# A change to a kernel

A Trainium2 kernel in Tile for eight cores. Each change is traced through the code before it is run; then its result is given, and at the end why.

## The kernel

This version passes the check below.

~~~python
import concourse.bass as bass
import concourse.tile as tile
from concourse import mybir
BF = mybir.dt.bfloat16
F32 = mybir.dt.float32
ACT = mybir.ActivationFunctionType
OP = mybir.AluOpType
GROUPS = [list(range(8))]
EPS_LN = 1e-5
EPS_RMS = 1e-6
NT = 16
PIECES = [[2, 3, 4, 5, 6, 7], [8, 9, 10, 11, 12, 13, 14, 15], [0, 1]]
CHUNKS = [1, 2, 3, 4, 5, 6, 7, 0]
def input_shard_spec():
    cores = ("core_a", "core_b", "hbm")
    return {
        "L0_attn_Wq": (None, cores),
        "L0_attn_Wk": (None, ("core_a", "core_b")),
        "L0_attn_Wv": (None, ("core_a", "core_b")),
    }
def kernel(tc, ins, outs):
    nc = tc.nc
    x = ins["L0_attn_x"]
    out = outs[0]
    from contextlib import ExitStack
    with ExitStack() as ctx:
        const = ctx.enter_context(tc.sbuf_pool(name="const", bufs=1))
        work = ctx.enter_context(tc.sbuf_pool(name="work", bufs=2))
        pwork = ctx.enter_context(tc.sbuf_pool(name="pwork", bufs=4))
        psS = ctx.enter_context(tc.psum_pool(name="psS", bufs=2))
        psO = ctx.enter_context(tc.psum_pool(name="psO", bufs=1))
        psM = ctx.enter_context(tc.psum_pool(name="psM", bufs=2))
        x_sb = const.tile([128, NT, 256], BF, name="x_sb")
        xv = x[0].rearrange("(t p) c -> p t c", p=128)
        nc.sync.dma_start(x_sb[:, 0:2, :], xv[:, 0:2, :])
        wqkv = const.tile([128, 2, 4, 128], BF, name="wqkv")
        nc.scalar.dma_start(wqkv[:, :, 0:2, :], ins["L0_attn_Wq"].rearrange("(c p) (h d) -> p c h d", p=128, d=128))
        nc.sync.dma_start(x_sb[:, 2:4, :], xv[:, 2:4, :])
        nc.scalar.dma_start(wqkv[:, :, 2, :], ins["L0_attn_Wk"].rearrange("(c p) d -> p c d", p=128))
        nc.scalar.dma_start(wqkv[:, :, 3, :], ins["L0_attn_Wv"].rearrange("(c p) d -> p c d", p=128))
        gvec = const.tile([128, 2], BF, name="gvec")
        nc.gpsimd.dma_start(gvec[:, 0:1], ins["L0_attn_gq"].rearrange("(p o) -> p o", o=1))
        nc.gpsimd.dma_start(gvec[:, 1:2], ins["L0_attn_gk"].rearrange("(p o) -> p o", o=1))
        for a, b in ((4, 8), (8, 12), (12, 16)):
            nc.sync.dma_start(x_sb[:, a:b, :], xv[:, a:b, :])
        sv = const.tile([128, 2, 6], BF, name="sv")
        nc.gpsimd.memset(sv[:], 0.0)
        graw = const.tile([128, 6, 256], BF, name="graw")
        uraw = const.tile([128, 6, 256], BF, name="uraw")
        draw = const.tile([128, 2, 768], BF, name="draw")
        dsv = const.tile([128, 2], BF, name="dsv")
        for w, dst, k in (("gate", graw, 0), ("up", uraw, 1)):
            nc.gpsimd.memset(dst[64:128, 5, :], 0.0)
            W = ins[f"L0_ffn_{w}_w"]
            nc.sync.dma_start(dst[:, 0:5, :], W[0:640, :].rearrange("(t p) c -> p t c", p=128))
            nc.sync.dma_start(dst[0:64, 5, :], W[640:704, :])
            s = ins[f"L0_ffn_{w}_s"]
            nc.gpsimd.dma_start(sv[:, k, 0:5], s[0:640].rearrange("(t p) -> p t", p=128))
            nc.gpsimd.dma_start(sv[0:64, k, 5:6], s[640:704].rearrange("(p o) -> p o", o=1))
        nc.gpsimd.memset(draw[:, :, 704:768], 0.0)
        nc.sync.dma_start(draw[:, :, 0:704], ins["L0_ffn_down_w"].rearrange("(c p) i -> p c i", p=128))
        nc.gpsimd.dma_start(dsv[:], ins["L0_ffn_down_s"].rearrange("(c p) -> p c", p=128))
        wo = const.tile([128, 16, 256], BF, name="wo")
        nc.sync.dma_start(wo[:], ins["L0_attn_Wo"].rearrange("(k p) c -> p k c", p=128))
        pid = nc.sync.partition_id()
        xown = []
        for i, tiles in enumerate(PIECES):
            xo = const.tile([16 * len(tiles), 256], BF, name=f"xown{i}")
            for k, t in enumerate(tiles):
                nc.sync.dma_start(xo[16 * k : 16 * k + 16, :], x[0, bass.ds(pid * 16 + t * 128, 16), :])
            xown.append(xo)
        ident = const.tile([128, 128], BF, name="ident")
        nc.gpsimd.memset(ident[:], 0.0)
        nc.gpsimd.affine_select(out=ident[:], in_=ident[:], compare_op=OP.not_equal, fill=1.0, base=0,
                                pattern=[[-1, 128]], channel_multiplier=1)
        mhalf = const.tile([128, 4], F32, name="mhalf")
        nc.gpsimd.memset(mhalf[:], -0.5)
        g2 = const.tile([128, 1], F32, name="g2")
        nc.vector.tensor_tensor(g2[:], gvec[:, 0:1], gvec[:, 1:2], OP.mult)
        qT = const.tile([128, 2, 2048], BF, name="qT")
        kT = const.tile([128, 2048], BF, name="kT")
        qkv = const.tile([128, NT, 4, 130], BF, name="qkv")
        nc.gpsimd.memset(qkv[:, :, 3, 128:129], 1.0)
        def prep(u):
            xc = work.tile([128, 2, 256], BF, name="xc")
            mv = work.tile([128, 2, 2], F32, name="mv")
            e1 = work.tile([128, 2], F32, name="e1")
            r4 = work.tile([128, 2, 4], F32, name="r4")
            ss = work.tile([128, 2, 4], F32, name="ss")
            for i in range(2):
                t = 2 * u + i
                st = work.tile([128, 6], F32, name="st", bufs=4)
                nc.vector.bn_stats(st[:], x_sb[:, t, :])
                nc.vector.bn_aggr(mv[:, i, :], st[:])
                nc.vector.tensor_scalar(xc[:, i, :], x_sb[:, t, :], mv[:, i, 0:1], None, OP.subtract)
            nc.vector.tensor_scalar(e1[:], mv[:, :, 1], EPS_LN, EPS_RMS, OP.add, OP.mult)
            nc.vector.tensor_scalar(ss[:, :, 3], mv[:, :, 1], EPS_LN, None, OP.add)
            xtp = psM.tile([128, 2, 256], BF, name="m")
            for c in range(2):
                for i in range(2):
                    nc.tensor.transpose(xtp[:, c, 128 * i : 128 * i + 128], xc[:, i, 128 * c : 128 * c + 128], ident[:])
            xT = work.tile([128, 2, 256], BF, name="xT")
            nc.vector.tensor_copy(xT[:], xtp[:])
            for i in range(2):
                t = 2 * u + i
                qp = psM.tile([128, 4, 128], F32, name="m")
                for c in range(2):
                    nc.tensor.matmul(qp[:], lhsT=xT[:, c, 128 * i : 128 * i + 128], rhs=wqkv[:, c], start=c == 0, stop=c == 1)
                for j in range(3):
                    junk = work.tile([128, 128], BF, name="junk")
                    nc.scalar.activation(junk[:], qp[:, j, :], ACT.Square, scale=128.0 ** -0.5, accum_out=ss[:, i, j : j + 1])
                nc.vector.tensor_scalar(ss[:, i, 0:3], ss[:, i, 0:3], e1[:, i : i + 1], None, OP.add)
                nc.gpsimd.tensor_tensor(r4[:, i, :], ss[:, i, :], mhalf[:], OP.pow)
                nc.vector.tensor_tensor(qkv[:, t, :, 0:128], qp[:], r4[:, i, :].unsqueeze(2).to_broadcast([128, 4, 128]), OP.mult)
            tp = psM.tile([128, 3, 256], BF, name="m")
            for j in range(3):
                for i in range(2):
                    nc.tensor.transpose(tp[:, j, 128 * i : 128 * i + 128], qkv[:, 2 * u + i, j, 0:128], ident[:])
            nc.vector.tensor_copy(qT[:, :, 256 * u : 256 * u + 256], tp[:, 0:2, :])
            nc.vector.tensor_scalar(kT[:, 256 * u : 256 * u + 256], tp[:, 2, :], g2[:], None, OP.mult)
        osb = [const.tile([128, len(t), 256], BF, name=f"osb{i}") for i, t in enumerate(PIECES)]
        where = {t: (i, k) for i, ts in enumerate(PIECES) for k, t in enumerate(ts)}
        def att(c):
            op = psO.tile([128, 2, 512], F32, name="o")
            q0 = 256 * c
            pend = []
            def pv(p, pt):
                for j in range(2):
                    kt = 2 * p + j
                    base = 512 * j
                    qts = [1] if (p == c and j == 1) else [0, 1]
                    for h in range(2):
                        for qt in qts:
                            if len(qts) == 1:
                                l = pt[:, base + 128 * h : base + 128 * h + 128]
                            else:
                                l = pt[:, base + 256 * h + 128 * qt : base + 256 * h + 128 * qt + 128]
                            last = 2 * c + qt
                            nc.tensor.matmul(op[:, qt, 129 * h : 129 * h + 129], lhsT=l, rhs=qkv[:, kt, 3, 0:129],
                                             start=kt == 0 and h == 0, stop=kt == last and h == 1, skip_group_check=True)
            for p in range(c + 1):
                s = psS.tile([128, 1024], F32, name="s")
                pt = pwork.tile([128, 1024], BF, name="pt")
                for j in range(2):
                    kt = 2 * p + j
                    lk = kT[:, 128 * kt : 128 * kt + 128]
                    if p == c and j == 1:
                        nc.tensor.matmul(s[:, 512:768].rearrange("p (h q) -> p h q", h=2), lhsT=lk,
                                         rhs=qT[:, :, q0 + 128 : q0 + 256], start=True, stop=True)
                    else:
                        nc.tensor.matmul(s[:, 512 * j : 512 * j + 512].rearrange("p (h q) -> p h q", h=2), lhsT=lk,
                                         rhs=qT[:, :, q0 : q0 + 256], start=True, stop=True)
                n = 768 if p == c else 1024
                nc.scalar.activation(pt[:, 0:n], s[:, 0:n], ACT.Exp, scale=128.0 ** -0.5)
                if p == c:
                    d0 = pt[:, 0:512].rearrange("p (h q) -> p h q", h=2)[:, :, 0:128]
                    d1 = pt[:, 512:768].rearrange("p (h q) -> p h q", h=2)
                    for d in (d0, d1):
                        nc.gpsimd.affine_select(out=d, in_=d, compare_op=OP.is_ge, fill=0.0, base=0,
                                                pattern=[[0, 2], [1, 128]], channel_multiplier=-1)
                pend.append((p, pt))
                if len(pend) > 1:
                    pv(*pend.pop(0))
            for e in pend:
                pv(*e)
            r = work.tile([128, 2, 2], F32, name="r")
            ov = op[:, :, 0:258].rearrange("p t (h e) -> p t h e", h=2)
            nc.vector.reciprocal(r[:], ov[:, :, :, 128])
            i, k = where[2 * c]
            dst = osb[i][:, k : k + 2, :].rearrange("p t (h d) -> p t h d", h=2)
            nc.vector.tensor_tensor(dst, ov[:, :, :, 0:128], r[:].unsqueeze(3).to_broadcast([128, 2, 2, 128]), OP.mult)
        rcv = [const.tile([16 * len(t), 8, 256], BF, name=f"rcv{i}") for i, t in enumerate(PIECES)]
        fin = [const.tile([128, len(t), 256], BF, name=f"fin{i}") for i, t in enumerate(PIECES)]
        def exchange(i):
            with tc.collective(replica_groups=GROUPS, shared_outs=[rcv[i][:]], sems=1) as cc:
                inc = cc.remote_dma_broadcast_einops(rcv[i][:], osb[i][:], remote_sem=cc.sems[0],
                                                     rearrange="R (S a) t c -> S (t a) R c")
                cc.wait_inc(cc.sems[0], inc, acquire=[rcv[i][:]])
        gT = const.tile([128, 2, 768], BF, name="gT")
        uT = const.tile([128, 2, 768], BF, name="uT")
        dT = const.tile([128, 6, 256], BF, name="dT")
        def weights():
            for k, (raw, T) in enumerate(((graw, gT), (uraw, uT))):
                for t in range(6):
                    nc.gpsimd.tensor_scalar(raw[:, t, :], raw[:, t, :], sv[:, k, t : t + 1], None, OP.mult)
                for c in range(2):
                    ps = psM.tile([128, 768], BF, name="m")
                    for t in range(6):
                        nc.tensor.transpose(ps[:, 128 * t : 128 * t + 128], raw[:, t, 128 * c : 128 * c + 128], ident[:])
                    nc.scalar.copy(T[:, c, :], ps[:])
            for c in range(2):
                nc.gpsimd.tensor_scalar(draw[:, c, :], draw[:, c, :], dsv[:, c : c + 1], None, OP.mult)
                ps = psM.tile([128, 768], BF, name="m")
                for t in range(6):
                    nc.tensor.transpose(ps[:, 128 * t : 128 * t + 128], draw[:, c, 128 * t : 128 * t + 128], ident[:])
                nc.vector.tensor_copy(dT[:, :, 128 * c : 128 * c + 128], ps[:].rearrange("p (t h) -> p t h", t=6))
        def post(i):
            n = 16 * len(PIECES[i])
            oT = work.tile([128, 16, n], BF, name=f"oT{i}", bufs=1)
            for half in range(2):
                ps = psM.tile([128, 8, n], BF, name="m")
                for k in range(8):
                    kk = 8 * half + k
                    nc.tensor.transpose(ps[:, k, :], rcv[i][:, kk // 2, 128 * (kk % 2) : 128 * (kk % 2) + 128], ident[0:n, 0:n])
                nc.vector.tensor_copy(oT[:, 8 * half : 8 * half + 8, :], ps[:])
            yp = psM.tile([n, 256], F32, name="m")
            for k in range(16):
                nc.tensor.matmul(yp[:], lhsT=oT[:, k, :], rhs=wo[:, k, :], start=k == 0, stop=k == 15)
            x2 = work.tile([n, 256], F32, name=f"x2{i}", bufs=1)
            nc.vector.tensor_tensor(x2[:], yp[:], xown[i][:], OP.add)
            st = work.tile([n, 6], F32, name="st2")
            m2 = work.tile([n, 2], F32, name="m2")
            r2 = work.tile([n, 1], F32, name="r2")
            nc.vector.bn_stats(st[:], x2[:])
            nc.vector.bn_aggr(m2[:], st[:])
            nc.vector.tensor_scalar(r2[:], m2[:, 1:2], EPS_LN, None, OP.add)
            nc.gpsimd.tensor_tensor(r2[:], r2[:], mhalf[0:n, 0:1], OP.pow)
            xn = work.tile([n, 256], BF, name=f"xn2{i}", bufs=1)
            nc.vector.tensor_scalar(xn[:], x2[:], m2[:, 0:1], r2[:], OP.subtract, OP.mult)
            ps = psM.tile([128, 2, n], BF, name="m")
            for c in range(2):
                nc.tensor.transpose(ps[:, c, :], xn[:, 128 * c : 128 * c + 128], ident[0:n, 0:n])
            xnT = work.tile([128, 2, n], BF, name=f"xnT{i}", bufs=1)
            nc.vector.tensor_copy(xnT[:], ps[:])
            hT = work.tile([128, 6, n], BF, name=f"hT{i}", bufs=1)
            for lo, hi in ((0, 3), (3, 6)):
                gp = psM.tile([128, 3, n], F32, name="m")
                up = psM.tile([128, 3, n], F32, name="m")
                for T, ps in ((gT, gp), (uT, up)):
                    for t in range(lo, hi):
                        for c in range(2):
                            nc.tensor.matmul(ps[:, t - lo, :], lhsT=T[:, c, 128 * t : 128 * t + 128], rhs=xnT[:, c, :],
                                             start=c == 0, stop=c == 1)
                th = work.tile([128, 3, n], F32, name=f"th{i}", bufs=2)
                nc.scalar.activation(th[:], gp[:], ACT.Tanh, scale=0.5)
                a = work.tile([128, 3, n], F32, name=f"a{i}", bufs=2)
                nc.vector.scalar_tensor_tensor(a[:], th[:], 1.0, gp[:], OP.add, OP.mult)
                nc.vector.scalar_tensor_tensor(hT[:, lo:hi, :], a[:], 0.5, up[:], OP.mult, OP.mult)
            dp = psM.tile([n, 256], F32, name="m")
            for t in range(6):
                nc.tensor.matmul(dp[:], lhsT=hT[:, t, :], rhs=dT[:, t, :], start=t == 0, stop=t == 5)
            y = work.tile([n, 256], BF, name=f"y{i}", bufs=1)
            nc.vector.tensor_tensor(y[:], dp[:], x2[:], OP.add)
            with tc.collective(replica_groups=GROUPS, shared_outs=[fin[i][:]], sems=1) as cc:
                inc = cc.remote_dma_broadcast_einops(fin[i][:], y[:], remote_sem=cc.sems[0],
                                                     repeat="R (t a) c -> S (R a) t c", sizes={"a": 16})
                cc.wait_inc(cc.sems[0], inc, acquire=[fin[i][:]])
            t0, t1 = PIECES[i][0], PIECES[i][-1] + 1
            nc.sync.dma_start(out[0].rearrange("(t p) c -> p t c", p=128)[:, t0:t1, :], fin[i][:])
        prep(0)
        done = 1
        for c in CHUNKS:
            while done <= c:
                prep(done)
                done += 1
            if c == 3:
                weights()
            att(c)
            if c == 3:
                exchange(0)
            if c == 6:
                post(0)
            if c == 7:
                exchange(1)
        exchange(2)
        post(1)
        post(2)
~~~

## The check

Each version is built for the chip and then run in the instruction-level simulator with its race detector on. The run must end, and the outputs must be finite and agree with the reference within bounds. A version can fail by a data race, a semaphore race, a deadlock, NaN or inf, wrong values, a read of memory that it has not written, or a refusal by the build. The simulator fills memory that was never written with NaN and refuses most reads of bytes that still belong to an earlier tile. Tile gives a tile its slot at its first write; tiles of one tag take their slots in the order in which the code first writes them, while other ready work may be reordered; a deadlock over slots is found when the kernel is built.

## Change 1, to the kernel above

~~~diff
--- before.py
+++ after.py
@@ -1,3 +1,4 @@
+from contextlib import ExitStack
 import concourse.bass as bass
 import concourse.tile as tile
 from concourse import mybir
@@ -5,11 +6,12 @@
 F32 = mybir.dt.float32
 ACT = mybir.ActivationFunctionType
 OP = mybir.AluOpType
+ET = mybir.EngineType
 GROUPS = [list(range(8))]
 EPS_LN = 1e-5
 EPS_RMS = 1e-6
 NT = 16
-PIECES = [[2, 3, 4, 5, 6, 7], [8, 9, 10, 11, 12, 13, 14, 15], [0, 1]]
+PIECES = [[2, 3, 4, 5, 6, 7], [8, 9, 10, 11, 12, 13], [14, 15, 0, 1]]
 CHUNKS = [1, 2, 3, 4, 5, 6, 7, 0]
 def input_shard_spec():
     cores = ("core_a", "core_b", "hbm")
@@ -22,14 +24,13 @@
     nc = tc.nc
     x = ins["L0_attn_x"]
     out = outs[0]
-    from contextlib import ExitStack
     with ExitStack() as ctx:
         const = ctx.enter_context(tc.sbuf_pool(name="const", bufs=1))
-        work = ctx.enter_context(tc.sbuf_pool(name="work", bufs=2))
-        pwork = ctx.enter_context(tc.sbuf_pool(name="pwork", bufs=4))
-        psS = ctx.enter_context(tc.psum_pool(name="psS", bufs=2))
+        work = ctx.enter_context(tc.sbuf_pool(name="work", bufs=3))
+        pwork = ctx.enter_context(tc.sbuf_pool(name="pwork", bufs=6))
+        psS = ctx.enter_context(tc.psum_pool(name="psS", bufs=3))
         psO = ctx.enter_context(tc.psum_pool(name="psO", bufs=1))
-        psM = ctx.enter_context(tc.psum_pool(name="psM", bufs=2))
+        psM = ctx.enter_context(tc.psum_pool(name="psM", bufs=3))
         x_sb = const.tile([128, NT, 256], BF, name="x_sb")
         xv = x[0].rearrange("(t p) c -> p t c", p=128)
         nc.sync.dma_start(x_sb[:, 0:2, :], xv[:, 0:2, :])
@@ -43,23 +44,22 @@
         nc.gpsimd.dma_start(gvec[:, 1:2], ins["L0_attn_gk"].rearrange("(p o) -> p o", o=1))
         for a, b in ((4, 8), (8, 12), (12, 16)):
             nc.sync.dma_start(x_sb[:, a:b, :], xv[:, a:b, :])
-        sv = const.tile([128, 2, 6], BF, name="sv")
-        nc.gpsimd.memset(sv[:], 0.0)
         graw = const.tile([128, 6, 256], BF, name="graw")
         uraw = const.tile([128, 6, 256], BF, name="uraw")
         draw = const.tile([128, 2, 768], BF, name="draw")
-        dsv = const.tile([128, 2], BF, name="dsv")
-        for w, dst, k in (("gate", graw, 0), ("up", uraw, 1)):
+        grow = const.tile([128, 768], BF, name="grow")
+        urow = const.tile([128, 768], BF, name="urow")
+        drow = const.tile([128, 256], BF, name="drow")
+        for w, dst, row in (("gate", graw, grow), ("up", uraw, urow)):
             nc.gpsimd.memset(dst[64:128, 5, :], 0.0)
+            nc.gpsimd.memset(row[:, 704:768], 0.0)
             W = ins[f"L0_ffn_{w}_w"]
             nc.sync.dma_start(dst[:, 0:5, :], W[0:640, :].rearrange("(t p) c -> p t c", p=128))
             nc.sync.dma_start(dst[0:64, 5, :], W[640:704, :])
-            s = ins[f"L0_ffn_{w}_s"]
-            nc.gpsimd.dma_start(sv[:, k, 0:5], s[0:640].rearrange("(t p) -> p t", p=128))
-            nc.gpsimd.dma_start(sv[0:64, k, 5:6], s[640:704].rearrange("(p o) -> p o", o=1))
+            nc.sync.dma_start(row[:, 0:704], ins[f"L0_ffn_{w}_s"][:].unsqueeze(0).to_broadcast([128, 704]))
         nc.gpsimd.memset(draw[:, :, 704:768], 0.0)
         nc.sync.dma_start(draw[:, :, 0:704], ins["L0_ffn_down_w"].rearrange("(c p) i -> p c i", p=128))
-        nc.gpsimd.dma_start(dsv[:], ins["L0_ffn_down_s"].rearrange("(c p) -> p c", p=128))
+        nc.sync.dma_start(drow[:], ins["L0_ffn_down_s"][:].unsqueeze(0).to_broadcast([128, 256]))
         wo = const.tile([128, 16, 256], BF, name="wo")
         nc.sync.dma_start(wo[:], ins["L0_attn_Wo"].rearrange("(k p) c -> p k c", p=128))
         pid = nc.sync.partition_id()
@@ -76,12 +76,13 @@
         mhalf = const.tile([128, 4], F32, name="mhalf")
         nc.gpsimd.memset(mhalf[:], -0.5)
         g2 = const.tile([128, 1], F32, name="g2")
-        nc.vector.tensor_tensor(g2[:], gvec[:, 0:1], gvec[:, 1:2], OP.mult)
-        qT = const.tile([128, 2, 2048], BF, name="qT")
-        kT = const.tile([128, 2048], BF, name="kT")
-        qkv = const.tile([128, NT, 4, 130], BF, name="qkv")
-        nc.gpsimd.memset(qkv[:, :, 3, 128:129], 1.0)
+        qT = [const.tile([128, 2, 256], BF, name=f"qT{u}") for u in range(8)]
+        kT = [const.tile([128, 256], BF, name=f"kT{u}") for u in range(8)]
+        qkv = [const.tile([128, 4, 130], BF, name=f"qkv{t}") for t in range(NT)]
+        for t in range(NT):
+            nc.gpsimd.memset(qkv[t][:, 3, 128:129], 1.0)
         def prep(u):
+            early = u < 3
             xc = work.tile([128, 2, 256], BF, name="xc")
             mv = work.tile([128, 2, 2], F32, name="mv")
             e1 = work.tile([128, 2], F32, name="e1")
@@ -95,15 +96,23 @@
                 nc.vector.tensor_scalar(xc[:, i, :], x_sb[:, t, :], mv[:, i, 0:1], None, OP.subtract)
             nc.vector.tensor_scalar(e1[:], mv[:, :, 1], EPS_LN, EPS_RMS, OP.add, OP.mult)
             nc.vector.tensor_scalar(ss[:, :, 3], mv[:, :, 1], EPS_LN, None, OP.add)
+            if u == 0:
+                nc.vector.tensor_tensor(g2[:], gvec[:, 0:1], gvec[:, 1:2], OP.mult)
+            yield
             xtp = psM.tile([128, 2, 256], BF, name="m")
-            for c in range(2):
-                for i in range(2):
+            for i in range(2):
+                for c in range(2):
                     nc.tensor.transpose(xtp[:, c, 128 * i : 128 * i + 128], xc[:, i, 128 * c : 128 * c + 128], ident[:])
             xT = work.tile([128, 2, 256], BF, name="xT")
-            nc.vector.tensor_copy(xT[:], xtp[:])
-            for i in range(2):
-                t = 2 * u + i
+            if early:
+                nc.scalar.copy(xT[:], xtp[:])
+            else:
+                nc.vector.tensor_copy(xT[:], xtp[:])
+            yield
+            qps = []
+            for i in range(2):
                 qp = psM.tile([128, 4, 128], F32, name="m")
+                qps.append(qp)
                 for c in range(2):
                     nc.tensor.matmul(qp[:], lhsT=xT[:, c, 128 * i : 128 * i + 128], rhs=wqkv[:, c], start=c == 0, stop=c == 1)
                 for j in range(3):
@@ -111,64 +120,54 @@
                     nc.scalar.activation(junk[:], qp[:, j, :], ACT.Square, scale=128.0 ** -0.5, accum_out=ss[:, i, j : j + 1])
                 nc.vector.tensor_scalar(ss[:, i, 0:3], ss[:, i, 0:3], e1[:, i : i + 1], None, OP.add)
                 nc.gpsimd.tensor_tensor(r4[:, i, :], ss[:, i, :], mhalf[:], OP.pow)
-                nc.vector.tensor_tensor(qkv[:, t, :, 0:128], qp[:], r4[:, i, :].unsqueeze(2).to_broadcast([128, 4, 128]), OP.mult)
+                yield
+            for i in range(2):
+                nc.vector.tensor_tensor(qkv[2 * u + i][:, :, 0:128], qps[i][:],
+                                        r4[:, i, :].unsqueeze(2).to_broadcast([128, 4, 128]), OP.mult)
+            yield
             tp = psM.tile([128, 3, 256], BF, name="m")
-            for j in range(3):
-                for i in range(2):
-                    nc.tensor.transpose(tp[:, j, 128 * i : 128 * i + 128], qkv[:, 2 * u + i, j, 0:128], ident[:])
-            nc.vector.tensor_copy(qT[:, :, 256 * u : 256 * u + 256], tp[:, 0:2, :])
-            nc.vector.tensor_scalar(kT[:, 256 * u : 256 * u + 256], tp[:, 2, :], g2[:], None, OP.mult)
+            for i in range(2):
+                for j in range(3):
+                    nc.tensor.transpose(tp[:, j, 128 * i : 128 * i + 128], qkv[2 * u + i][:, j, 0:128], ident[:])
+            if early:
+                nc.scalar.copy(qT[u][:], tp[:, 0:2, :])
+            else:
+                nc.vector.tensor_copy(qT[u][:], tp[:, 0:2, :])
+            nc.vector.tensor_scalar(kT[u][:], tp[:, 2, :], g2[:], None, OP.mult)
+            yield
         osb = [const.tile([128, len(t), 256], BF, name=f"osb{i}") for i, t in enumerate(PIECES)]
         where = {t: (i, k) for i, ts in enumerate(PIECES) for k, t in enumerate(ts)}
-        def att(c):
-            op = psO.tile([128, 2, 512], F32, name="o")
-            q0 = 256 * c
-            pend = []
-            def pv(p, pt):
-                for j in range(2):
-                    kt = 2 * p + j
-                    base = 512 * j
-                    qts = [1] if (p == c and j == 1) else [0, 1]
-                    for h in range(2):
-                        for qt in qts:
-                            if len(qts) == 1:
-                                l = pt[:, base + 128 * h : base + 128 * h + 128]
-                            else:
-                                l = pt[:, base + 256 * h + 128 * qt : base + 256 * h + 128 * qt + 128]
-                            last = 2 * c + qt
-                            nc.tensor.matmul(op[:, qt, 129 * h : 129 * h + 129], lhsT=l, rhs=qkv[:, kt, 3, 0:129],
-                                             start=kt == 0 and h == 0, stop=kt == last and h == 1, skip_group_check=True)
-            for p in range(c + 1):
-                s = psS.tile([128, 1024], F32, name="s")
-                pt = pwork.tile([128, 1024], BF, name="pt")
-                for j in range(2):
-                    kt = 2 * p + j
-                    lk = kT[:, 128 * kt : 128 * kt + 128]
-                    if p == c and j == 1:
-                        nc.tensor.matmul(s[:, 512:768].rearrange("p (h q) -> p h q", h=2), lhsT=lk,
-                                         rhs=qT[:, :, q0 + 128 : q0 + 256], start=True, stop=True)
-                    else:
-                        nc.tensor.matmul(s[:, 512 * j : 512 * j + 512].rearrange("p (h q) -> p h q", h=2), lhsT=lk,
-                                         rhs=qT[:, :, q0 : q0 + 256], start=True, stop=True)
-                n = 768 if p == c else 1024
-                nc.scalar.activation(pt[:, 0:n], s[:, 0:n], ACT.Exp, scale=128.0 ** -0.5)
-                if p == c:
-                    d0 = pt[:, 0:512].rearrange("p (h q) -> p h q", h=2)[:, :, 0:128]
-                    d1 = pt[:, 512:768].rearrange("p (h q) -> p h q", h=2)
-                    for d in (d0, d1):
-                        nc.gpsimd.affine_select(out=d, in_=d, compare_op=OP.is_ge, fill=0.0, base=0,
-                                                pattern=[[0, 2], [1, 128]], channel_multiplier=-1)
-                pend.append((p, pt))
-                if len(pend) > 1:
-                    pv(*pend.pop(0))
-            for e in pend:
-                pv(*e)
-            r = work.tile([128, 2, 2], F32, name="r")
-            ov = op[:, :, 0:258].rearrange("p t (h e) -> p t h e", h=2)
-            nc.vector.reciprocal(r[:], ov[:, :, :, 128])
-            i, k = where[2 * c]
-            dst = osb[i][:, k : k + 2, :].rearrange("p t (h d) -> p t h d", h=2)
-            nc.vector.tensor_tensor(dst, ov[:, :, :, 0:128], r[:].unsqueeze(3).to_broadcast([128, 2, 2, 128]), OP.mult)
+        otile = {}
+        def emit_s(c, kt):
+            s = psS.tile([128, 512], F32, name="s")
+            pt = pwork.tile([128, 512], BF, name="pt")
+            lk = kT[kt // 2][:, 128 * (kt % 2) : 128 * (kt % 2) + 128]
+            n = 128 if kt == 2 * c + 1 else 256
+            sv = s[:, 0 : 2 * n].rearrange("p (h q) -> p h q", h=2)
+            nc.tensor.matmul(sv, lhsT=lk, rhs=qT[c][:, :, 256 - n : 256], start=True, stop=True)
+            nc.scalar.activation(pt[:, 0 : 2 * n], s[:, 0 : 2 * n], ACT.Exp, scale=128.0 ** -0.5)
+            if kt >= 2 * c:
+                d = pt[:, 0 : 2 * n].rearrange("p (h q) -> p h q", h=2)[:, :, 0:128]
+                nc.gpsimd.affine_select(out=d, in_=d, compare_op=OP.is_ge, fill=0.0, base=0,
+                                        pattern=[[0, 2], [1, 128]], channel_multiplier=-1)
+            return pt
+        def emit_pv(c, kt, pt):
+            n = 128 if kt == 2 * c + 1 else 256
+            for qt in (1,) if n == 128 else (0, 1):
+                if kt == 0:
+                    otile[c, qt] = psO.tile([128, 2, 256], F32, name=f"o{qt}")
+                o = otile[c, qt].rearrange("p a b -> p (a b)") if False else otile[c, qt]
+                last = kt == 2 * c + qt
+                for h in range(2):
+                    off = n * h + (128 * qt if n == 256 else 0)
+                    nc.tensor.matmul(o[:, h, 0:129], lhsT=pt[:, off : off + 128], rhs=qkv[kt][:, 3, 0:129],
+                                     start=kt == 0 and h == 0, stop=last and h == 1, skip_group_check=True)
+                if last:
+                    r = work.tile([128, 2], F32, name="r")
+                    nc.vector.reciprocal(r[:], o[:, :, 128])
+                    i, k = where[2 * c + qt]
+                    dst = osb[i][:, k, :].rearrange("p (h d) -> p h d", h=2)
+                    nc.vector.tensor_tensor(dst, o[:, :, 0:128], r[:].unsqueeze(2).to_broadcast([128, 2, 128]), OP.mult)
         rcv = [const.tile([16 * len(t), 8, 256], BF, name=f"rcv{i}") for i, t in enumerate(PIECES)]
         fin = [const.tile([128, len(t), 256], BF, name=f"fin{i}") for i, t in enumerate(PIECES)]
         def exchange(i):
@@ -180,20 +179,20 @@
         uT = const.tile([128, 2, 768], BF, name="uT")
         dT = const.tile([128, 6, 256], BF, name="dT")
         def weights():
-            for k, (raw, T) in enumerate(((graw, gT), (uraw, uT))):
-                for t in range(6):
-                    nc.gpsimd.tensor_scalar(raw[:, t, :], raw[:, t, :], sv[:, k, t : t + 1], None, OP.mult)
+            for raw, row, T in ((graw, grow, gT), (uraw, urow, uT)):
                 for c in range(2):
                     ps = psM.tile([128, 768], BF, name="m")
                     for t in range(6):
                         nc.tensor.transpose(ps[:, 128 * t : 128 * t + 128], raw[:, t, 128 * c : 128 * c + 128], ident[:])
-                    nc.scalar.copy(T[:, c, :], ps[:])
+                    nc.vector.tensor_tensor(T[:, c, :], ps[:], row[:], OP.mult)
+                    yield
             for c in range(2):
-                nc.gpsimd.tensor_scalar(draw[:, c, :], draw[:, c, :], dsv[:, c : c + 1], None, OP.mult)
-                ps = psM.tile([128, 768], BF, name="m")
+                ps = psM.tile([128, 6, 128], BF, name="m")
                 for t in range(6):
-                    nc.tensor.transpose(ps[:, 128 * t : 128 * t + 128], draw[:, c, 128 * t : 128 * t + 128], ident[:])
-                nc.vector.tensor_copy(dT[:, :, 128 * c : 128 * c + 128], ps[:].rearrange("p (t h) -> p t h", t=6))
+                    nc.tensor.transpose(ps[:, t, :], draw[:, c, 128 * t : 128 * t + 128], ident[:])
+                nc.vector.tensor_tensor(dT[:, :, 128 * c : 128 * c + 128], ps[:],
+                                        drow[:, 128 * c : 128 * c + 128].unsqueeze(1).to_broadcast([128, 6, 128]), OP.mult)
+                yield
         def post(i):
             n = 16 * len(PIECES[i])
             oT = work.tile([128, 16, n], BF, name=f"oT{i}", bufs=1)
@@ -203,6 +202,7 @@
                     kk = 8 * half + k
                     nc.tensor.transpose(ps[:, k, :], rcv[i][:, kk // 2, 128 * (kk % 2) : 128 * (kk % 2) + 128], ident[0:n, 0:n])
                 nc.vector.tensor_copy(oT[:, 8 * half : 8 * half + 8, :], ps[:])
+                yield
             yp = psM.tile([n, 256], F32, name="m")
             for k in range(16):
                 nc.tensor.matmul(yp[:], lhsT=oT[:, k, :], rhs=wo[:, k, :], start=k == 0, stop=k == 15)
@@ -215,6 +215,7 @@
             nc.vector.bn_aggr(m2[:], st[:])
             nc.vector.tensor_scalar(r2[:], m2[:, 1:2], EPS_LN, None, OP.add)
             nc.gpsimd.tensor_tensor(r2[:], r2[:], mhalf[0:n, 0:1], OP.pow)
+            yield
             xn = work.tile([n, 256], BF, name=f"xn2{i}", bufs=1)
             nc.vector.tensor_scalar(xn[:], x2[:], m2[:, 0:1], r2[:], OP.subtract, OP.mult)
             ps = psM.tile([128, 2, n], BF, name="m")
@@ -222,6 +223,7 @@
                 nc.tensor.transpose(ps[:, c, :], xn[:, 128 * c : 128 * c + 128], ident[0:n, 0:n])
             xnT = work.tile([128, 2, n], BF, name=f"xnT{i}", bufs=1)
             nc.vector.tensor_copy(xnT[:], ps[:])
+            yield
             hT = work.tile([128, 6, n], BF, name=f"hT{i}", bufs=1)
             for lo, hi in ((0, 3), (3, 6)):
                 gp = psM.tile([128, 3, n], F32, name="m")
@@ -236,6 +238,7 @@
                 a = work.tile([128, 3, n], F32, name=f"a{i}", bufs=2)
                 nc.vector.scalar_tensor_tensor(a[:], th[:], 1.0, gp[:], OP.add, OP.mult)
                 nc.vector.scalar_tensor_tensor(hT[:, lo:hi, :], a[:], 0.5, up[:], OP.mult, OP.mult)
+                yield
             dp = psM.tile([n, 256], F32, name="m")
             for t in range(6):
                 nc.tensor.matmul(dp[:], lhsT=hT[:, t, :], rhs=dT[:, t, :], start=t == 0, stop=t == 5)
@@ -245,23 +248,72 @@
                 inc = cc.remote_dma_broadcast_einops(fin[i][:], y[:], remote_sem=cc.sems[0],
                                                      repeat="R (t a) c -> S (R a) t c", sizes={"a": 16})
                 cc.wait_inc(cc.sems[0], inc, acquire=[fin[i][:]])
-            t0, t1 = PIECES[i][0], PIECES[i][-1] + 1
-            nc.sync.dma_start(out[0].rearrange("(t p) c -> p t c", p=128)[:, t0:t1, :], fin[i][:])
-        prep(0)
-        done = 1
-        for c in CHUNKS:
-            while done <= c:
-                prep(done)
-                done += 1
-            if c == 3:
-                weights()
-            att(c)
-            if c == 3:
-                exchange(0)
-            if c == 6:
-                post(0)
-            if c == 7:
-                exchange(1)
-        exchange(2)
-        post(1)
-        post(2)
+            ov = out[0].rearrange("(t p) c -> p t c", p=128)
+            k = 0
+            tiles = PIECES[i]
+            while k < len(tiles):
+                e = k + 1
+                while e < len(tiles) and tiles[e] == tiles[e - 1] + 1:
+                    e += 1
+                nc.sync.dma_start(ov[:, tiles[k] : tiles[k] + e - k, :], fin[i][:, k:e, :])
+                k = e
+            yield
+        steps = [(c, kt) for c in CHUNKS for kt in range(2 * c + 2)]
+        fill = {}
+        def at(c, gens, first=0, last=None):
+            fill.setdefault(c, []).append((gens, first, last))
+        def zipped(*gens):
+            gens = list(gens)
+            while gens:
+                for g in list(gens):
+                    if next(g, "end") == "end":
+                        gens.remove(g)
+                    else:
+                        yield
+        def count(kind):
+            return {"prep": 6, "weights": 6, "post": 8}[kind]
+        with tc.manual_schedule(engines={ET.PE, ET.Activation, ET.DVE, ET.Pool}):
+            preps = {u: prep(u) for u in range(8)}
+            for g in (0, 0, 0, 1, 0, 0, 1, 0, 1, 1, 2, 1, 1):
+                next(preps[g], None)
+            plan = {
+                1: [(preps[2], 5)],
+                2: [(preps[3], 6)],
+                3: [(preps[4], 6)],
+                4: [(preps[5], 6)],
+                5: [(preps[6], 6), ("w", 6)],
+                6: [(preps[7], 6)],
+                7: [("p0", 8)],
+                0: [],
+            }
+            named = {"w": weights(), "p0": post(0), "p1": post(1), "p2": post(2)}
+            pend = []
+            def flush(n):
+                while len(pend) > n:
+                    emit_pv(*pend.pop(0))
+            for c in CHUNKS:
+                ns = 2 * c + 2
+                items = []
+                for g, k in plan[c]:
+                    g = named[g] if isinstance(g, str) else g
+                    items += [g] * k
+                usable = max(1, ns - 1)
+                emitted = 0
+                for kt in range(ns):
+                    pend.append((c, kt, emit_s(c, kt)))
+                    want = min(len(items), -(-len(items) * (kt + 1) // usable))
+                    while emitted < want:
+                        next(items[emitted], None)
+                        emitted += 1
+                    flush(2)
+                if c == 4:
+                    exchange(0)
+                if c == 7:
+                    flush(2)
+            flush(0)
+            exchange(1)
+            exchange(2)
+            for _ in named["p1"]:
+                pass
+            for _ in named["p2"]:
+                pass
~~~

### Trace

1. The diff, in order.
- Imports: `ExitStack` moves to the top and `ET` is added.
- `PIECES`: pieces become 6, 6 and 4 tiles, the last being `[14, 15, 0, 1]`.
- Pools: `work` goes 2 to 3, `pwork` 4 to 6, `psS` 2 to 3, `psM` 2 to 3.
- FFN scales: `sv`, `dsv` become broadcast rows `grow`, `urow`, `drow`.
- `qT`, `kT`, `qkv` become lists of tiles; the `g2` product moves into `prep(0)`.
- `prep`, `weights`, `post` become generators; the early `prep` copies go to ScalarE.
- `att` becomes `emit_s` and `emit_pv`, with tiles `s` [128,512] and `o0`, `o1` [128,2,256].
- Output DMA: split into consecutive runs.
- Driver: a `manual_schedule` over PE, Activation, DVE and Pool, with `plan` and `pend`.

2. PSUM space. `s` is 512 × 4 = 2048 B, one bank, three buffers: 3. `o0` and `o1` are 2 × 256 × 4 = 2048 B each, one buffer: 2. The largest `m` is `qp`, 4 × 128 × 4 = 2048 B; `[128, 8, n]` BF with n = 96 is 1536 B; three buffers: 3. The sum is exactly 8 of 8 banks. SBUF: the constants come to roughly 100 KiB and `work` is small, against about 208 KiB usable. Both fit.

3. Pieces. `rcv[2]` has 16 × 4 = 64 partitions in order (t a), and `xown[2]` loads tile `t` at `16 * k`, the same order. `where` gives 14→(2,0), 15→(2,1), 0→(2,2), 1→(2,3). The output loop for `[14,15,0,1]`: k = 0 gives e = 2, so `ov[:, 14:16, :]` takes `fin[:, 0:2, :]`; k = 2 gives e = 4, so `ov[:, 0:2, :]` takes `fin[:, 2:4, :]`. The old single slice would have broken here; the run loop is what makes the new piece order correct.

4. Scales. Is the algebra kept? Formerly row i of `graw` was multiplied by s[i] before transposition; now `T[:, c, :]` has i along the free dimension and is multiplied by `row[:]`. For down, the output channel 128c + h is on the free axis of `ps`, and `drow[:, 128 * c : 128 * c + 128]` is broadcast over t. Same products. Columns 704:768 of the rows are memset, and the padding of `graw`, `uraw`, `draw` is still memset. The DVE multiply has one PSUM input and one SBUF input; the Trainium skill's PSUM page allows at most one tensor input from PSUM. The DMA source repeats through a zero step, which is allowed for a source. The load moves from gpsimd to sync, which cannot cast. The scale dtype is not printed; the BF destination suggests BF, and this stays a small doubt.

5. Generator counts. `prep` yields after stats, `xT`, `qp` i=0, `qp` i=1, `qkv`, `kT`: six. The opening list has six zeros, six ones and one two, so preps 0 and 1 finish and prep 2 has five stages left; `plan[1]` gives `(preps[2], 5)`. `weights` yields 4 + 2 = 6. `post` yields 2 + 1 + 1 + 2 + 1 = 7, and `plan[7]` gives 8, so the collective inside the seventh stage is emitted.

6. Are all items emitted? For c = 1, ns = 4, usable = 3, five items: `want` is 2, 4, 5. For c = 5, ns = 12, usable = 11, twelve items: kt = 0 gives 2, kt = 10 gives 12. For c = 7, usable = 15 and eight items: kt = 14 gives 8. For c = 0 there are none. So `qT[2]`, `kT[2]` exist before chunk 2, prep 7 is complete before chunk 7, and `gT`, `uT`, `dT` are written in chunk 5 before `post(0)` in chunk 7. `g2` is written in the first stage of prep 0, before `kT[0]` reads it.

7. Slots of `m` in fixed order: can a tile wait for a reader issued later? The opening stages give xtp0, qp00, qp01, then the `qkv` reads, then xtp1, tp0, qp10, qp11, reads, tp1. At most the two `qp` tiles stay live between stages, and while they are live no other tile but one short-lived `m` could be needed; three slots cover it. In chunk 5 the items are six of prep 6 and then six of weights, sequential. In `post`, `gp` and `up` are live together and released in the same stage; `ps`, `yp`, `dp` have their readers right after. No cycle.

8. Slots elsewhere. `pend` holds at most three `pt` before `flush(2)` against six buffers. `s` is read by its Exp at once. `o0` of chunk c+1 is first written at its kt = 0, emitted from `pend` after kt = 2c of chunk c, whose `reciprocal` and multiply precede it. `r`, `ss`, `r4`, `e1` have three buffers and at most two preps overlap beyond stats. The orders on the four engines are all taken from one program order, so slot waits point backwards.

9. Attention arithmetic. For kt = 2c, n = 256 and the mask covers queries 0:128 of each head; for kt = 2c+1, n = 128 and `qT[c][:, :, 128:256]` is used with a full diagonal mask. `off` is 256h + 128qt, or 128h when n = 128. `last` is kt = 2c for qt 0 and 2c+1 for qt 1; c = 0 gives kt = 0 starting and finishing `o0`, then kt = 1 finishing `o1`. All of `pt` that is read was written by the Exp over `0 : 2 * n`.

10. Accumulation in `o`. `start` is only at kt = 0, h = 0, and clears the bits of the whole bank; h = 1 finds clear bits and overwrites, the PSUM page's first-matmul-only idiom with disjoint columns. `o0` and `o1` now have separate banks, so neither start clears the other. Column 128 comes from the ones memset in each `qkv[t]`.

11. A bank conflict: in early preps `nc.scalar.copy(qT[u][:], tp[:, 0:2, :])` and the DVE `tensor_scalar` of `tp[:, 2, :]` read one bank from two engines. By the skill that collides even for two reads if simultaneous. Tile orders same-bank pairs of two engines within a tensor, and `tp` is one tensor; the manual order concerns queues and the dependencies remain. `o`, `s` and `qps` rest on the same tracking.

12. Collectives. `osb[0]` covers chunks 1 to 3; the last two PVs of chunk 3 flush at the start of chunk 4 (kt = 0 and 1), and `exchange(0)` follows chunk 4. `exchange(1)` and `exchange(2)` follow `flush(0)`. `post(0)` reads `rcv[0]` in chunk 7. All cores issue the same order: exchange 0, fin 0, exchanges 1 and 2, fin 1, fin 2, so no two cores wait crosswise. How a collective's signals sit inside `manual_schedule` is not printed.

13. Names and leftovers. `at`, `zipped`, `count`, `fill` are unused; `... if False else otile[c, qt]` never evaluates the rearrange. Operands stay at partition 0, and Pool touches no PSUM.

14. Weighing. No fault was found. The riskiest access is the shared `tp` bank in early preps, closed by Tile's bank tracking; the slot order is closed by the stage counts in step 7. Remaining doubt lies in the collectives within the manual schedule and the scale dtype. The forecast is a pass.

Verdict before the run: it passes the check (chance of passing: 77 in 100).

### Result

The version passed the check.

## Why change 1 passed

A near version deadlocked:

~~~text
concourse.bass_interp.DeadlockException: Deadlock detected!
Tile m_315 (needed by I-316, InstMatmult from kernel.py::117) is waiting for a slot of tag 'm' (without tag= or offset=, a tile's tag is its name) of pool 'psM' (bufs=3); all of that tag's slots are held by m_282, m_293, m_304.
If the tiles on a line above must be live at the same time, raise bufs= for their tag or give some of them another tag.
Core 0, ins I-317, InstMatmult from kernel.py::117 deadlocked waiting for instruction I-316, InstMatmult from kernel.py::117 to start in instruction I-317
[cut]
~~~

From that version to this one:

~~~diff
--- before.py
+++ after.py
@@ -275,5 +275,5 @@
         with tc.manual_schedule(engines={ET.PE, ET.Activation, ET.DVE, ET.Pool}):
             preps = {u: prep(u) for u in range(8)}
-            for g in (0, 1, 0, 1, 0, 1, 0, 1, 0, 1, 2, 0, 1):
+            for g in (0, 0, 0, 1, 0, 0, 1, 0, 1, 1, 2, 1, 1):
                 next(preps[g], None)
             plan = {
~~~

The riskiest place is the opening of the manual schedule, where `qp` tiles share tag `m` (`psM`, three slots) and stay held until the DVE multiply into `qkv`, two stages later for `i = 0`.

The line that keeps it right is `for g in (0, 0, 0, 1, 0, 0, 1, 0, 1, 1, 2, 1, 1):`. Prep 0 writes both its `qp` tiles and reads them in its fifth stage before prep 1 reaches its first `qp`. At most two `qp` are held at once.

The near version's order puts the third and fourth stages of preps 0 and 1 alternately: four `qp` writes come before any fifth stage. Line 117 of the message, counted through the diff, is the `qp` matmul. The fourth write, prep 1's `i = 1`, is m_315 and waits for a slot; m_282, m_293 and m_304 are the other three. The multiply that would free one stands on DVE behind prep 1's `ss[:, i, 0:3]` addition, which needs Squares of the missing tile. `manual_schedule` lists DVE, so that order evidently holds, and the cycle closes.

The rule comes from message and code: at each tile's first write, the last reads of enough earlier tiles of its tag must not stand, in the fixed order of their engine, behind that write or behind work that needs the tile.

On a chip. No chip run of this version is shown, and a pass in the simulator leaves that open.

The trace in hindsight. The forecast was right. Step 7 decided it, listing the opening and finding at most two live `qp` against three slots.

Step 8 is false in "so slot waits point backwards": one program order does not give that. The near version also has one, and m_315 waits on reads that come later in it. What holds here is the specific order traced in step 7.

Step 13 is false in "Operands stay at partition 0": `nc.gpsimd.memset(dst[64:128, 5, :], 0.0)` starts at partition 64. The change leaves that line as it was, and the forecast did not turn on it.

Step 5's six, six and one, seven `post` stages, and step 6's counts recount correctly. The pass settles, for build and simulator, step 4's scale dtype and step 12's collectives in the manual schedule, both resting on lines not printed; `cc.wait_inc` itself holds no engine by default, but accesses to its acquired buffers wait.

To carry over. When a change fixes engine order and interleaves generators that share a tile tag, list the first writes and last reads in that order and check that no write needs one slot more than `bufs` before a release.
